# A change to a kernel

A Trainium2 kernel in raw Bass for eight cores. Each change is traced through the code before it is run; then its result is given, and at the end why.

## The inputs

The reference program's inputs, by name, type and shape, before any split over the cores:

~~~text
x: float32 [5120, 64]
adj: float32 [5120, 5120]
L0_gnn_W_u: float32 [64, 64]
L0_gnn_diag_u: float32 [2048]
L0_gnn_par_u: float32 [2]
L0_gnn_W_i: float32 [64, 64]
L0_gnn_diag_i: float32 [3072]
L0_gnn_par_i: float32 [2]
L0_gnn_ln_gamma: float32 [64]
L0_gnn_ln_beta: float32 [64]
L1_gnn_W: float32 [64, 64]
L1_gnn_Theta: float32 [64, 64]
L1_gnn_Wq: float32 [64, 64]
L1_gnn_bq: float32 [64]
L1_gnn_Wv: float32 [64, 64]
L1_gnn_bv: float32 [64]
~~~

## The kernel

This version passes the check below. Parts that the changes do not touch are left out, as marked.

~~~python
import math
import numpy as np
import concourse.bass as bass
import concourse.mybir as mybir
FP32 = mybir.dt.float32
FP32R = mybir.dt.float32r
INT32 = mybir.dt.int32
ALU = mybir.AluOpType
ACT = mybir.ActivationFunctionType
AX = mybir.AxisListType
P = 128
N = 5120
D = 64
NB = N // P
NU = 2048
UB = NU // P
BANK = 512
NQ = N // BANK
PER = BANK // P
CORES = 8
OWN = N // CORES
OB = OWN // P
OUB = NU // CORES // P
PANELS = (1024, 1024, 1024, 1024, 512, 256, 256)
PANEL_AT = tuple(sum(PANELS[:n]) for n in range(len(PANELS)))
CHUNK = (512, 512, 512, 512, 512, 256, 256)
CHUNKS_OF = tuple(cols // chunk for cols, chunk in zip(PANELS, CHUNK))
LATE = 4
LATE_AT = tuple((at - PANEL_AT[LATE]) // P for at in PANEL_AT)
SLOTS = 5
TILE = OB * max(PANELS)
PARTS = CORES
PART = OB
SMALL = 4 * D + NB + 4
def units():
    out = [(0, 0, 2), (0, 2, 3)] + [(0, first, OB) for first in range(OB, NB, OB)]
    for panel in range(1, LATE):
        out += [(panel, first, OB) for first in range(0, NB, OB)]
    out += [(LATE, 0, OB), (LATE, OB, OB)] + [(panel, 0, OB) for panel in range(LATE + 1, len(PANELS))]
    out += [(LATE, first, OB) for first in range(2 * OB, NB, OB)]
    for panel in range(LATE + 1, len(PANELS)):
        out += [(panel, first, OB) for first in range(OB, NB - OB, OB)]
        out += [(panel, NB - OB, OB)] if panel < len(PANELS) - 1 else [(panel, NB - OB, 3), (panel, NB - 2, 2)]
    return out
def places():
    out, fill, at, nth, ends = [], 0, 0, 0, [0]
    for u, (panel, _, n) in enumerate(UNITS):
        size = n * PANELS[panel]
        if at + size > TILE:
            fill, at, nth = fill + 1, 0, 0
            ends.append(u)
        out.append((fill % SLOTS, at, nth, ends[fill - SLOTS + 1] if fill >= SLOTS else 0))
        at, nth = at + size, nth + 1
    return out
def loads():
    counts, out = {}, []
    for slot, _, nth, _ in PLACES:
        counts[slot, nth] = counts.get((slot, nth), 0) + 16
        out.append(counts[slot, nth])
    return out
UNITS = units()
PLACES = places()
LOADED_AT = loads()
FIRST = sum(used == 0 for _, _, _, used in PLACES)
NTHS = 1 + max(nth for _, _, nth, _ in PLACES)
PANEL_END = [max(u for u, unit in enumerate(UNITS) if unit[0] == panel) + 1 for panel in range(len(PANELS))]
EDGE_AT = [(panel, OB) for panel in range(1, len(PANELS))]
ROWS_AT = {(panel, (2 + j) * OB): (2 * j, 2) for panel in range(1, len(PANELS)) for j in range(PANELS[panel - 1] // P // 2)}
TOP_AT = (LATE, 5 * OB)
COPY_ROWS_AT, FOLD_AT = (len(PANELS) - 1, 2 * OB), (len(PANELS) - 1, 4 * OB)
CHUNKS = [(2 * BANK * c, 2 * BANK, 2 * (c % 4)) for c in range(N // (2 * BANK))]
CHUNKS_BESIDE = [(5 * BANK * h + c, cols, bank) for h in range(2)
                 for c, cols, bank in ((0, 2 * BANK, 0), (2 * BANK, 2 * BANK, 2), (4 * BANK, BANK, 7))]
RING_A = 6
RING_B = 4
PAIRS = NB // 2
PAIR_SLOTS = RING_A // 2
TGS = NB // 2
T_BUFS = 5
HALF = 4 * N // 2
LN_EPS = 1e-5
EPS = 1e-6
# ... lines 83 to 89 stand in the diff
class Chain:
    def __init__(self, eng, sem, n=0):
        self.eng, self.sem, self.n = eng, sem, n
    def __call__(self, ins):
        self.n += 1
        ins.then_inc(self.sem, 1)
        self.eng.wait_ge(self.sem, self.n)
def newton(nc, link, y, v, tmp):
    link(nc.vector.tensor_tensor(tmp, y, y, ALU.mult))
    link(nc.vector.scalar_tensor_tensor(tmp, tmp, -0.5, v, ALU.mult, ALU.mult))
    link(nc.vector.scalar_tensor_tensor(y, tmp, 1.5, y, ALU.add, ALU.mult))
def inv_sqrt(nc, link, out, v, sd, tmp):
    link(nc.vector.reciprocal(out, sd))
    newton(nc, link, out, v, tmp)
class Memory:
    def __init__(self, nc, start=None):
        self.nc, self.end = nc, -(-(nc.sbuf_base if start is None else start) // 32) * 32
    def at(self, name, offset, shape, dt=FP32):
        return self.nc.alloc_sbuf_tensor_at(name, shape, dt, offset=offset)
    def take(self, size):
        offset, self.end = self.end, self.end + -(-size // 32) * 32
        assert self.end <= self.nc.sbuf_usable_end, self.end
        return offset
    def new(self, name, shape, dt=FP32):
        size = 4
        for n in shape[1:]:
            size *= n
        return self.at(name, self.take(size), shape, dt)
class Kernel:
    def __init__(self, nc, ins, out):
        self.nc, self.i = nc, ins
        self.sems, self.spare = {}, []
        self.x_v = ins["x"].rearrange("(b p) d -> p b d", p=P)
        self.out_v = out
        self.adj_v = ins["adj"].rearrange("(b p) n -> b p n", p=P)
        self.hp_v = nc.dram_tensor("pruned", (N, N), FP32).ap().rearrange("(b p) n -> b p n", p=P)
        m = Memory(nc)
        self.flag = m.new("flag", [1, 1], INT32)
        self.buffers_at = m.end
        region = [m.take(4 * N) for _ in range(9)]
        self.ring = [m.at(f"ring{r}", region[r], [P, N]) for r in range(RING_A)]
        self.work = [m.at(f"work{r}", region[4 + r], [P, N]) for r in range(2)]
        self.stat_op = m.at("stat_op", region[6], [P, N], FP32R)
        self.mov_hi = m.at("mov_hi", region[7], [P, N], FP32R)
        self.mov_lo = m.at("mov_lo", region[8], [P, N], FP32R)
        self.colsum = m.at("colsum", region[6], [P, 3 * BANK])
        self.colsum_rows = m.at("colsum_rows", region[6] + 12 * BANK, [NB, P])
        self.xn4 = [m.at(f"xn4{r}", region[6] + (12 + 4 * r) * BANK + 4 * P, [P, PER, 2, D]) for r in range(4)]
        self.n_t8 = [m.at(f"n_t8{r}", region[6] + (NQ - 2 + r) * 4 * BANK, [P, BANK]) for r in range(2)]
        self.wide = m.at("wide", region[5], [P, N // 2])
        self.tall = m.at("tall", region[5] + HALF, [P, NB, D])
        self.h = m.at("h", region[6], [P, NB, D])
        self.emb = m.at("emb", region[6] + HALF, [P, NB, D])
        self.xin = m.at("xin", region[7], [P, NB, D])
        self.xc = m.at("xc", region[7] + HALF, [P, NB, D])
        self.sq = m.at("sq", region[8], [P, NB, D])
        self.col_t = m.at("col_t", region[7], [P, N // 2])
        self.col = m.at("col", region[7] + HALF, [P, NB, D])
        self.adj_t = [m.at(f"adj_t{g}", region[7] + g * 4 * BANK, [P, BANK]) for g in range(T_BUFS)]
        o = region[8] + HALF
        self.h_t = [m.at(f"h_t{r}", o + r * 4 * BANK, [D, BANK]) for r in range(2)]
        self.diag_rows = m.at("diag_rows", o + 8 * BANK, [NB, P])
        self.w_ui = [m.at(f"w_{c}", o + 8 * BANK + 4 * P + j * 4 * D, [D, D]) for j, c in enumerate("ui")]
        self.beta = m.at("beta", o + 8 * BANK + 4 * P + 8 * D, [P, D])
        o = region[8]
        self.w_vw = m.at("w_vw", o, [P, 2, 2 * D])
        self.vw = m.at("vw", o + 1024, [P, 2, 2 * D])
        self.h2_t = m.at("h2_t", o + 2560, [P, 2 * P])
        self.n_t = m.at("n_t", o + 3584, [P, P])
        self.ln_in = m.at("ln_in", o + 4096, [P, 2, D])
        self.ln_out = m.at("ln_out", o + 4608, [P, 2, D])
        self.xw_sq = m.at("xw_sq", o + 5120, [P, D])
        self.gamma = m.at("gamma", o + 5376, [P, D])
        self.b_vw = m.at("b_vw", o + 5632, [P, 2 * D])
        self.n_t4 = [m.at(f"n_t4{r}", region[4] + r * 4 * BANK, [D, BANK]) for r in range(2)]
        self.msg = m.at("msg", region[8], [P, NB, D])
        self.g_w = m.at("g_w", region[4] + 24 * BANK, [D, 2 * D])
        self.g_b = m.at("g_b", region[4] + 24 * BANK + 8 * D, [P, D])
        self.g_xw = m.at("g_xw", region[4] + 24 * BANK + 12 * D, [P, PER, D])
        self.g_dv = m.at("g_dv", region[4] + 24 * BANK + 28 * D, [P, 1])
        self.own_out = m.at("own_rows_out", region[0], [P, OB, D])
        self.place = m.at("place", region[1], [P, CORES])
        self.x1 = m.new("x1", [P, NB, D])
        self.n1 = m.new("n1", [P, NB, D])
        self.ident = m.new("ident", [P, P])
        self.sel = m.new("sel", [P, P])
        self.stat_blk = [m.new(f"stat_blk{r}", [P, P], FP32R) for r in range(2)]
        self.e_blk = [m.new(f"e_blk{r}", [P, D]) for r in range(2)]
        self.w_q8 = m.new("w_q8", [P, 2, 2 * D])
        self.b_q2 = m.new("b_q2", [P, 1])
        self.b_q8 = m.new("b_q8", [P, 1])
        self.ones = m.new("ones", [P, 1])
        self.squares = m.new("squares", [P, 2, NB])
        self.ssq_xw, self.sq_n = self.squares[:, 0, :], self.squares[:, 1, :]
        self.norms = m.at("norms", region[8] + (NQ - 1) * 4 * BANK, [P, 2, NB])
        self.inv_norms = m.at("inv_norms", region[8] + (NQ - 1) * 4 * BANK + 8 * NB, [P, 2, NB])
        self.feat_mag = m.new("feat_mag", [P, NB])
        self.structural = m.new("structural", [P, NB])
        self.rows = m.new("rows", [P, NB])
        self.rows2 = m.new("rows2", [P, NB])
        self.rows3 = m.new("rows3", [P, NB])
        self.comp_mask = m.new("comp_mask", [P, NB])
        self.z = m.new("z", [P, NB])
        self.rz = m.new("rz", [P, NB])
        self.inv_norm = m.new("inv_norm", [P, NB])
        self.conn = m.new("conn", [P, NB])
        self.par = m.new("par", [P, 4])
        self.parp = m.new("parp", [P, 2])
        self.bn = [m.new(f"bn{j}", [P, 6]) for j in range(2)]
        self.mv = m.new("mv", [P, 2, 2])
        self.pair = [m.new(f"pair{j}", [P, 2, 1]) for j in range(3)]
        self.one = [m.new(f"one{j}", [P, 1]) for j in range(4)]
        self.mx = m.new("mx", [P, len(CHUNKS_BESIDE)])
        self.nmax = [m.new(f"nmax{r}", [P, 1]) for r in range(2)]
        self.rz_blk = [m.new(f"rz_blk{r}", [P, 1]) for r in range(2)]
        self.row1 = m.new("row1", [1, P])
        self.ones_row = m.new("ones_row", [1, P])
        self.theta = m.new("theta", [D, D])
        self.begun, self.first_stored = self.sem("begun"), self.sem("first_stored")
        self.ps = nc.alloc_psum_tensor("ps", [P, 8 * BANK], FP32)
    def sem(self, name):
        assert name not in self.sems, name
        self.sems[name] = self.spare.pop(0) if self.spare else self.nc.alloc_semaphore(name)
        return self.sems[name]
    def fresh_semaphores(self):
        used = {sem.num: sem for sem in self.sems.values() if sem not in (self.begun, self.first_stored)}
        with self.nc.Block() as block:
            @block.gpsimd
            def _(pool):
                first = min(used)
                for n in range(min(used), max(used) + 1):
                    if n + 1 not in used:
                        pool.sem_clear(range(first, n + 1))
                        first = n + 2
            for engine in (block.sync, block.scalar, block.vector, block.tensor):
                @engine
                def _(eng):
                    eng.wait_ge(self.begun, 1)
        self.sems = {"begun": self.begun, "first_stored": self.first_stored}
        self.spare = [used[n] for n in sorted(used)]
    def sem_list(self, name, n):
        return [self.sem(f"{name}{j}") for j in range(n)]
    def bank(self, b, cols=BANK, first=0, rows=slice(0, P)):
        return self.ps[rows, b * BANK + first:b * BANK + first + cols]
    def half_acc(self, q, cols=BANK, first=0):
        return self.bank(q // 2, cols, first, slice(D * (q % 2), D * (q % 2) + D))
def load_ring(k, eng, src, loaded, used, ring, down, resident, per=1):
    def load(s, r, turn):
        if s < ring:
            if resident:
                return
        else:
            at_least(eng, used, (s - ring + 1) * per)
        b = NB - 1 - s if down else s
        eng.dma_start(k.ring[slot_of(r, ring, down)][:], src[b]).then_inc(loaded[r], 16)
    for s in range(NB):
        load(s, s % ring, s // ring)
def slot_of(r, ring, down):
    return (NB - 1 - r if down else r) % ring
def wait_loaded(eng, loaded, r, turn, resident):
    at_least(eng, loaded[r], 16 * turn + (0 if resident else 16))
def column_pass(k, tag, src, operand, ring, down=False, resident=False, degrees=False,
                first=None, between=None):
    nc = k.nc
    loaded, used = k.sem_list(f"{tag}_loaded", ring), k.sem(f"{tag}_used")
    placed = k.sem(f"{tag}_operand_placed")
    first, between = first or {}, between or {}
    with nc.Block() as block:
        @block.sync
        def _(sp):
            if "sync" in first:
                first["sync"](sp)
            load_ring(k, sp, src, loaded, used, ring, down, resident)
        @block.gpsimd
        def _(pool):
            if "gpsimd" in first:
                first["gpsimd"](pool)
        @block.scalar
        def _(act):
            if "scalar" in first:
                first["scalar"](act)
            def place(s, r, turn):
                if "scalar" in between and s < ring:
                    between["scalar"](act, s)
                if s >= 2:
                    act.wait_ge(used, s - 1)
                nc.scalar.activation(k.e_blk[r % 2][:], operand[:, NB - 1 - s if down else s, :],
                                     ACT.Copy).then_inc(placed, 1)
            for s in range(NB):
                place(s, s % ring, s // ring)
        @block.vector
        def _(dve):
            if "vector" in first:
                first["vector"](dve)
        @block.tensor
        def _(pe):
            if "tensor" in first:
                first["tensor"](pe)
            def product(s, r, turn):
                if "tensor" in between and s < ring:
                    between["tensor"](pe, s)
                pe.wait_ge(placed, s + 1)
                wait_loaded(pe, loaded, r, turn, resident)
                rows = k.ring[slot_of(r, ring, down)]
                begin = s == 0
                for q in range(NQ):
                    done = nc.tensor.matmul(k.half_acc(q), k.e_blk[r % 2][:], rows[:, q * BANK:(q + 1) * BANK],
                                            start=begin, stop=True, skip_group_check=True)
                if degrees:
                    for q in range(NQ):
                        done = nc.tensor.matmul(k.bank(5 + q // 4, rows=slice(32 * (q % 4), 32 * (q % 4) + 1)),
                                                k.ones[:], rows[:, q * BANK:(q + 1) * BANK],
                                                start=begin, stop=True, skip_group_check=True)
                done.then_inc(used, 1)
            for s in range(NB):
                product(s, s % ring, s // ring)
def by_blocks(k, tag, wide, tall, scale=None):
    nc = k.nc
    out, turned, read = k.sem(f"{tag}_out"), k.sem(f"{tag}_turned"), k.sem(f"{tag}_read")
    tall_v = tall[:].rearrange("p (q h m) d -> p q h m d", h=2, m=PER)
    with nc.Block() as block:
# ... lines 311 to 427 left out
        whole = [P, NB, D]
# ... lines 429 to 471 left out
    order = list(range(BACK_AT + 1)) + ["back"] + list(range(BACK_AT + 1, N_AT + 1)) + ["n"] \
# ... lines 473 to 843 left out
def component_mask(k, tag, layer):
# ... lines 845 to 851 left out
    with nc.Block() as block:
# ... lines 853 to 881 left out
        def _(dve):
# ... lines 883 to 886 left out
            for bank, (first_block, per) in enumerate(SUM_BANKS):
                src = k.bank(bank, per * P).rearrange("p (m h c) -> p h m c", m=per, h=4)[:, :, :, 0]
                dst = k.rows[:, first_block:first_block + 4 * per].rearrange("p (h m) -> p h m", h=4)
                link(nc.vector.tensor_scalar(dst, src, 0.5 / N, None, ALU.mult))
# ... lines 891 to 895 left out
            link(nc.vector.tensor_scalar(k.comp_mask[:], k.rows3[:], k.one[3][:], THRESHOLDS[layer], ALU.mult, ALU.is_ge))
# ... lines 897 to 1043 left out
def rows_times(k, tag, src, weights, bank, cols, consume, before=None, scalar_before=None):
# ... lines 1045 to 1108 left out
def node_operand(k, tag, layer):
# ... lines 1110 to 1114 left out
    with nc.Block() as block:
# ... lines 1116 to 1131 left out
        def _(dve):
# ... lines 1133 to 1142 left out
            link(nc.vector.tensor_scalar(k.rows3[:], k.rows3[:], k.one[3][:], THRESHOLDS[layer], ALU.mult, ALU.is_ge))
# ... lines 1144 to 1230 left out
def remaining_edges(k, tag, layer):
    nc = k.nc
    prune_pass(k, f"{tag}_prune", THRESHOLDS[layer])
# ... lines 1234 to 1256 left out
        self.ring = [m.new(f"own_ring{r}", [P, TILE]) for r in range(SLOTS)]
# ... lines 1258 to 1286 left out
def own_rows(k):
# ... lines 1288 to 1300 left out
    x1_ready, eps_set, gamma_ready = k.sem("own_x1_ready"), k.sem("own_eps_set"), k.sem("own_gamma_ready")
# ... lines 1302 to 1349 left out
    def gpsimd_powers(pool):
        pool.wait_ge(x_loaded, 16)
        nc.gpsimd.tensor_scalar(o.gamma, o.gamma, math.sqrt(D), None, ALU.mult).then_inc(gamma_ready, 1)
# ... lines 1353 to 1391 left out
    def scalar_stream(act):
# ... lines 1393 to 1401 left out
        act.dma_start(k.out_v, o.rest[:]).then_inc(k.first_stored, 16)
# ... lines 1403 to 1409 left out
    def vector_stream(dve):
# ... lines 1411 to 1449 left out
        def flag():
# ... lines 1451 to 1456 left out
            link(nc.vector.tensor_scalar(k.flag[:], o.top_one[:], NO_EDGE_BELOW, None, ALU.is_ge))
        def set_eps(first, count):
            at = H2_BANKS[first] * BANK + D
            nc.vector.memset(k.ps[:, at:at + (count - 1) * BANK + 1:BANK], math.sqrt(D * LN_EPS)).then_inc(eps_set, 1)
# ... lines 1461 to 1617 left out
def select_own(k):
    nc, o = k.nc, k.own_out
    placed, summed, stored = k.sem("place_loaded"), k.sem("chosen_summed"), k.sem("chosen_stored")
    with nc.Block() as block:
        @block.sync
        def _(sp):
            sp.dma_start(k.place[:], k.i["place"].partition_broadcast(P)).then_inc(placed, 16)
            sp.wait_ge(summed, 2 * CORES + 1)
            sp.wait_ge(k.first_stored, 16)
# ... lines 1627 to 1662 left out
def program(nc, ins, out):
# ... lines 1664 to 1667 left out
    for engine in nc.engines.values():
# ... lines 1669 to 1673 left out
    with nc.Block() as block:
        @block.sync
        def _(sp):
            sp.wait_ge(k.first_stored, 16)
# ... lines 1678 to 1685 left out
def slab_of(users, items, c):
    nu, ni = NU // CORES, (N - NU) // CORES
# ... lines 1688 to 1702 left out
    for core in range(CORES):
# ... lines 1704 to 1719 left out
~~~

## The check

Each version is built for the chip and then run in the instruction-level simulator with its race detector on. The run must end, and the outputs must be finite and agree with the reference within bounds. A version can fail by a data race, a semaphore race, a deadlock, NaN or inf, wrong values, a read of memory that it has not written, or a refusal by the build. The simulator fills memory that was never written with NaN and refuses most reads of bytes that still belong to an earlier tile. The race detector takes semaphore waits and drains, with what follows from them, as order. Queue order serves between TensorE's matmuls and transposes, except in the row-tile case below; on another engine it does not order a compute instruction's write after an earlier compute instruction's read, whatever the distance. It also counts as data races, when nothing orders them, two engines on one PSUM bank and 32-partition quadrant, reads included; two matmuls from different row tiles of one tiling mode into one bank and quadrant; and two Pool instructions in which different Q7 cores both read or both write the same 16 partitions, the cores being counted from each operand's start partition. A wait on an engine's compute instruction covers its earlier compute instructions. Most reads of SBUF or PSUM bytes last written under another tensor's name are refused, padding included.

## Change 1, to the kernel above

~~~diff
--- before.py
+++ after.py
@@ -83,7 +83,7 @@
 NORM_MIN = 1e-16
 THRESHOLDS = (0.000244, 0.000244 + (1.0 - 0.9048374180359595) * (0.0003 - 0.000244))
 LOWEST = -3.0e38
-NO_EDGE_BELOW = 0.99 * math.log(N * min(THRESHOLDS)) / 2
+NO_EDGE_BELOW = -1.0
 def at_least(eng, sem, value):
     if value > 0:
         eng.wait_ge(sem, value)
~~~

### Trace

1. The diff has one hunk. `NO_EDGE_BELOW` goes from `0.99 * math.log(N * min(THRESHOLDS)) / 2` to `-1.0`. The only printed use is `tensor_scalar(k.flag[:], o.top_one[:], NO_EDGE_BELOW, None, ALU.is_ge)`. It touches `k.flag`, a [1,1] INT32 tile. No buffer, bank, semaphore or shape changes.

2. Old value: N * 0.000244 = 5120 * 0.000244 = 1.249, its log is 0.2226, and times 0.99 / 2 that is 0.110. The old flag is 1 only if `top_one` reaches 0.110. The form log(N·t)/2 fits a bound e^s / (N·e^-s) >= t, so `top_one` looks like a bound on the size s of a score. Such a bound is at least 0, so above -1. The new flag is therefore 1 for any finite `top_one` of that kind.

3. Is the operand legal? The immediate is still one Python float and the output tile is the same; the Trainium skill says an instruction immediate on VectorE is fp32. -1.0 is exact. `is_ge` gives 1 or 0, which the INT32 flag holds. The instruction keeps its `link`, so its increment and wait stay. Nothing changes for the build: both branches were emitted before.

4. Which way does a flag of 1 lead? The name says "no edge below": a low value means no edge survives and the short answer suffices. A flag of 1 should select the general path, with `remaining_edges`, `fresh_semaphores` and `select_own`. The branch itself lies in lines 1669 to 1673, left out. If that reading holds, the change is conservative: more work, same mathematics. The reverse reading would skip needed work, but the constant's name and derivation speak against it.

5. Does the general path hold up where it is printed? In `column_pass`, ring 6: loads s = 0..5 have no wait; s = 6 waits `used` >= 1, and s = 39 waits 34, the product of s = 33 that last read that slot. The product of s = 6 (r = 0, turn 1) waits 32 on `loaded[0]`; s = 39 (r = 3, turn 6) waits 112. Each slot has its own semaphore and its next load waits for its product, so no two loads share a semaphore in flight. Closed.

6. `e_blk`: place s writes `e_blk[r % 2]`. Rings 6 and 4 are even, so r % 2 = s % 2. Place 2 waits `used` >= 1, place 39 waits 38, which is product 37, the last reader of that block. Closed by `act.wait_ge(used, s - 1)`.

7. PSUM: `half_acc(q)` fills banks 0 to 4, partitions 0-63 for even q and 64-127 for odd q. Do two groups with `start` clear each other? The skill puts the zero region at bank × written quadrants, and these are disjoint. Degrees go to banks 5, 6, 7 at rows 32 * (q % 4), one quadrant each; also disjoint.

8. Semaphores reused on that path: `fresh_semaphores` clears runs of used numbers. With n + 1 unused it clears first..n and sets first = n + 2; the trip at n + 1 then clears nothing if n + 2 is used. `begun` and `first_stored` are excluded and stay in `sems`. The new block ends before the reused ones are named. The increment of `begun` is not printed.

9. Output order: `act.dma_start(k.out_v, o.rest[:]).then_inc(k.first_stored, 16)` writes the short answer, and `select_own` waits `sp.wait_ge(k.first_stored, 16)` after `summed`, before its store as far as printed. The two writes of `out` are thus ordered. The `sp.wait_ge(k.first_stored, 16)` in `program` likewise stands for the other branch or entry.

10. Values when no edge survives: the general path then prunes everything by `THRESHOLDS`, which is unchanged, and must meet empty rows. `EPS`, `LN_EPS` and `NORM_MIN` exist as guards, but the lines that guard `z`, `conn` and `inv_norm` are left out. NaN there cannot be ruled out from print, nor shown.

11. Weighing: the change makes the flag test pass everywhere and so sends each core into the general path. No printed line in that path shows a race, stale read or count mismatch. The riskiest access is the second write of `out`, closed by the `first_stored` wait. Remaining risk lies in unseen general-path code, with a race or a zero-row NaN next. The forecast is a pass.

Verdict before the run: it passes the check (chance of passing: 77 in 100).

### Result

The version failed with a data race.

~~~text
RaceCondition: Single-core race (core 0)
WRITE(w_u_86) without proper synchronization with prior op READ(own_rest_174) that updates first_stored to 16, but this WRITE only waited on first_stored >= 0. Both are SDMA packets (numbered per (queue, engine) ring, over the whole run, in the order their producers registered them): prior is packets on HWDGE queue of Activation (qActDynamicHW) engines 0,1,2,3,4,5,6,7,8,9,10,11,12,13,14,15 (#0 on engine 0); current is packets on HWDGE queue of Activation (qActDynamicHW) engines 0,1,2,3,4,5,6,7,8,9,10,11,12,13,14,15 (#1 on engine 0): the two DMAs spray these bytes over their engines differently [cut]
Prior Instruction I-579 : ACT DMACopy wait:S[own_x1_ready]>=5 out=[dt.float32@own_out_set:[[320, 128], [1, 320]]] in=[dt.float32@own_rest_174_set:[[320, 128], [1, 320]]] queue=qActDynamicHW mode=Copy oob_is_err=True cce_op=AluOpType.bypass single_packet=False ant_dge_precooked=True  update:S[first_stored]+=16
Current Instruction I-2130 : ACT DMACopy out=[dt.float32@w_u_86_set:[[64, 64], [1, 64]]] in=[dt.float32@W_u_set:[[64, 64], [1, 64]]] queue=qActDynamicHW mode=Copy oob_is_err=True cce_op=AluOpType.bypass single_packet=False ant_dge_precooked=False  update:S[own_tile_loaded10]+=16
~~~

## Trying a fix

The message, cut after its remark on how the DMAs spray, sets the ACT store I-579, which reads `own_rest_174` and adds 16 to `first_stored`, against the later load I-2130, which writes `w_u_86`. The load increments `own_tile_loaded10`, a number reused from `spare`, so it comes after `fresh_semaphores`. Its bytes overlap `own_rest`, and it waited for `first_stored` >= 0. Queue order supplies no completion, least of all with differing sprays. The printed engines there wait only for `begun`; `select_own` waits for 16 far later, on SP. `NO_EDGE_BELOW = -1.0` set it off by taking this path. Every engine must see the full 16 before old buffers are reused. `fresh_semaphores` serves because it keeps `first_stored` uncleared and covers other overlaying writes.

~~~diff
--- before.py
+++ after.py
@@ -217,4 +217,5 @@
             @block.gpsimd
             def _(pool):
+                pool.wait_ge(self.first_stored, 16)
                 first = min(used)
                 for n in range(min(used), max(used) + 1):
@@ -226,4 +227,5 @@
                 def _(eng):
                     eng.wait_ge(self.begun, 1)
+                    eng.wait_ge(self.first_stored, 16)
         self.sems = {"begun": self.begun, "first_stored": self.first_stored}
         self.spare = [used[n] for n in sorted(used)]
~~~

All five engines now wait for the store's only increment of 16 before the general path reuses SBUF, so the `w_u` load follows the read of `own_rest`. ACT issued that store earlier, in `own_rows`, and `first_stored` is not cleared, so no deadlock is expected and the later wait in `select_own` still holds. No space or count changes. The main risk is a second fault in the general path, which the old threshold likely left unrun. Chance of passing: 80 in 100.

The patched version passed the check.

The run confirms that waiting for `first_stored` before old buffers are reused closes the reported pair; the patched version was not run on a chip. "Every engine must see the full 16" is false: TensorE writes PSUM only. The patch cures the fault but orders more than needed, giving up possible overlap of the store with other engines' work. "The printed engines there wait only for `begun`" does not hold for Pool, whose printed body had no wait before its clears. The Pool wait was not tested alone. That the general path went unrun before is a guess.

## Why change 1 failed

The rule is in the Trainium skill's DMA page: one issuing queue does not order DMAs across the 16 engines, and the completion semaphore does. Within one ring a later write does come after an earlier read, but different spraying removes that help. Before the change, likely `top_one` stayed below 0.110 and this path was not taken.

On a chip the store could read weights in place of rows. `select_own` likely rewrites `out` afterwards, with its store left out, so lasting harm is unclear (not run).

The trace in hindsight. Step 9 went wrong. It quoted `act.dma_start(k.out_v, o.rest[:]).then_inc(k.first_stored, 16)` and asked only about the two writes of `out`. A DMA has a source too: nobody asked when `o.rest` may be overwritten. Both waits on `first_stored` printed before the fix are on `sp` and come after the `w_u` load; neither holds ACT before it.

Step 8 read `fresh_semaphores` for the clears and noted only that the increment of `begun` is not printed; it did not ask whether `eng.wait_ge(self.begun, 1)`, the only wait printed there for ACT, covers the earlier store. It also noted that `first_stored` stays alive without asking who waits for it.

Overlap could be suspected: five `own_ring` slots take 5 * 20480 = 102400 bytes and the nine regions 184320, together 286720, above the roughly 208 KiB usable. `self.buffers_at = m.end` likely marks a shared start. The exact place of `own_rest` is not printed.

Step 9's remark that the wait in `program` stands for "the other branch or entry" was a guess. Step 10's NaN doubt did not materialise: the patched version passed. Step 11's remark that no printed line in that path shows a race cannot be called false from print, since the `w_u` load is left out as well. Its forecast of a pass was wrong, and so was ranking the second write of `out` as the riskiest access: the printed ACT store, followed in `fresh_semaphores` on ACT by a wait on `begun` alone, was the access to weigh.

To carry over. When a changed constant sends a run into another branch whose buffers reuse the same SBUF, list the DMAs still in flight at the branch and check that the next write into each one's source, and the next read or write of its destination, is ordered after a wait for its full completion count, made by the engine that does or issues the access or by one that it has since waited for. The same issuing queue is not enough: with no wait, it orders only a later write after an earlier read, and only within one ring.
